# A change to a kernel

A Trainium2 kernel in raw Bass. Each change is traced through the code before it is run; then its result is given, and at the end why.

## The inputs

The reference program's inputs, by name, type and shape:

~~~text
x: float32 [2, 256, 256]
ctx_1024: float32 [2, 4096, 256]
mask_BxS2_bk0: bool [2, 4096]
mask_BxS2_ik0: int32 [2, 4096]
L0_xattn_Wq: float32 [256, 256]
L0_xattn_bq: float32 [256]
L0_xattn_Wk: float32 [256, 256]
L0_xattn_bk: float32 [256]
L0_xattn_Wv: float32 [256, 256]
L0_xattn_bv: float32 [256]
L0_xattn_Wo: float32 [256, 256]
L0_xattn_bo: float32 [256]
L0_attn_scale1: float32 [256]
L0_attn_scale2: float32 [256]
L0_attn_gamma: float32 [256]
L0_attn_qkv_w: float32 [768, 256]
L0_attn_proj_w: float32 [256, 256]
L0_attn_proj_b: float32 [256]
L0_attn_conv1_w: float32 [512, 256]
L0_attn_conv1_b: float32 [512]
L0_attn_conv2_w: float32 [256, 512]
L0_attn_conv2_b: float32 [256]
L0_ffn_w1_w: float32 [1024, 256]
L0_ffn_w1_s: float32 [1024]
L0_ffn_w2_w: float32 [1024, 256]
L0_ffn_w2_s: float32 [1024]
L0_ffn_h1_w: float32 [1024, 1024]
L0_ffn_h1_s: float32 [1024]
L0_ffn_h2_w: float32 [1024, 1024]
L0_ffn_h2_s: float32 [1024]
L0_ffn_w3_w: float32 [256, 1024]
L0_ffn_w3_s: float32 [256]
L1_xattn_Wq: float32 [256, 256]
L1_xattn_bq: float32 [256]
L1_xattn_Wk: float32 [256, 256]
L1_xattn_bk: float32 [256]
L1_xattn_Wv: float32 [256, 256]
L1_xattn_bv: float32 [256]
L1_attn_Wq: float32 [256, 256]
L1_attn_Wk: float32 [256, 256]
L1_attn_Wv: float32 [256, 256]
L1_attn_gamma: float32 [1]
L1_ffn_gate_w: float32 [8, 256]
L1_ffn_w_gate: float32 [8, 128, 256]
L1_ffn_w_up: float32 [8, 128, 256]
L1_ffn_w_down: float32 [8, 256, 128]
L2_xattn_Wq: float32 [256, 256]
L2_xattn_bq: float32 [256]
L2_xattn_Wk: float32 [256, 256]
L2_xattn_bk: float32 [256]
L2_xattn_Wv: float32 [256, 256]
L2_xattn_bv: float32 [256]
L2_attn_W_k: float32 [256, 256]
L2_attn_W_v: float32 [256, 256]
L2_attn_W_o: float32 [256, 256]
L2_ffn_router_w: float32 [256, 8]
L2_ffn_router_b: float32 [8]
L2_ffn_routed_w1: float32 [8, 256, 128]
L2_ffn_routed_w3: float32 [8, 256, 128]
L2_ffn_routed_w2: float32 [8, 128, 256]
L2_ffn_shared_w1: float32 [2, 256, 128]
L2_ffn_shared_w3: float32 [2, 256, 128]
L2_ffn_shared_w2: float32 [2, 128, 256]
L3_xattn_q_w: float32 [256, 256]
L3_xattn_q_b: float32 [256]
L3_xattn_k_w: float32 [256, 256]
L3_xattn_k_b: float32 [256]
L3_xattn_v_w: float32 [256, 256]
L3_xattn_v_b: float32 [256]
L3_attn_Wq: float32 [256, 256]
L3_attn_Wk: float32 [256, 256]
L3_attn_Wv: float32 [512, 256]
L3_attn_Wg: float32 [512, 256]
L3_attn_Wo: float32 [256, 512]
L3_attn_gnorm_w: float32 [128]
L3_ffn_wq: float32 [256, 256]
L3_ffn_bq: float32 [256]
L3_ffn_wk: float32 [256, 256]
L3_ffn_bk: float32 [256]
L3_ffn_wv: float32 [256, 256]
L3_ffn_bv: float32 [256]
L3_ffn_wo: float32 [256, 256]
L3_ffn_bo: float32 [256]
L3_ffn_ln1_g: float32 [256]
L3_ffn_ln1_b: float32 [256]
L3_ffn_ln2_g: float32 [256]
L3_ffn_ln2_b: float32 [256]
L3_ffn_wr: float32 [256, 8]
L3_ffn_w1: float32 [8, 256, 1024]
L3_ffn_b1: float32 [8, 1024]
L3_ffn_w2: float32 [8, 1024, 256]
L3_ffn_b2: float32 [8, 256]
~~~

## The kernel

This version passes the check below. Parts that the changes do not touch are left out, as marked.

~~~python
import itertools
from contextlib import ExitStack
import numpy as np
import concourse.bass as bass
from concourse import mybir
ALU = mybir.AluOpType
ACT = mybir.ActivationFunctionType
F32 = mybir.dt.float32
BF16 = mybir.dt.bfloat16
U8 = mybir.dt.uint8
I32 = mybir.dt.int32
AX = mybir.AxisListType.X
T = 512
# ... lines 14 to 17 left out
PACK = {
    "c": [("ident", 128), ("triu", 128), ("iota8", 32), ("ones", 128)],
    "s0": [("Wq", 512), ("Wk", 512), ("Wv", 512), ("Wo", 512), ("bq", 2), ("bk", 2), ("bv", 2), ("bo", 256)],
    "s1": [("qkv", 1536), ("proj", 512), ("conv1", 1024), ("conv2", 1024), ("s1", 2), ("s2", 2),
           ("gamma", 256), ("pb", 256), ("c1b", 4), ("c2b", 256), ("bd16", 128)],
    "s2": [("w1", 2048), ("w2", 2048), ("w3", 2048), ("w1s", 8), ("w2s", 8), ("h1s", 8), ("h2s", 8), ("w3s", 256)],
    "s2h": [(f"h{i}", 1024) for i in range(16)],
    "s3": [("Wq", 512), ("Wk", 512), ("Wv", 512), ("bq", 2), ("bk", 2), ("bv", 256)],
    "s4": [("Wq", 512), ("Wk", 512), ("Wv", 512), ("gamma", 1)],
    "s5": [("gate", 16), ("esel", 1024)] + [(f"{k}{e}", 256) for e in range(8) for k in ("g", "u", "d")],
    "s6": [("Wq", 512), ("Wk", 512), ("Wv", 512), ("bq", 2), ("bk", 2), ("bv", 256)],
# ... lines 29 to 35 stand in the diff
            ("g1", 2), ("b1n", 2), ("g2", 256), ("b2n", 256), ("wr", 16), ("b1", 64), ("b2", 256), ("dsel", 128),
            ("iota", 128)],
    "s11e": [(f"{k}{e}", 2048) for e in range(8) for k in ("w1_", "w2_")],
}
def places():
    at, where, span = 0, {}, {}
    for stage, entries in PACK.items():
        start = at
        for name, cols in entries:
            where[stage, name] = (at - start, cols)
# ... lines 46 to 48 left out
WHERE, SPAN, TOTAL = places()
class Silent:
    def then_inc(self, *a):
        return self
    def op(self, *a, **k):
        return self
    wait_ge = dma_start = matmul = transpose = activation = copy = mul = op
    tensor_scalar = tensor_tensor = tensor_copy = tensor_reduce = reciprocal = op
    memset = bn_stats = bn_aggr = scalar_tensor_tensor = op
class Program:
    def __init__(self, name, e, semaphore, at):
        self.name, self.e, self.semaphore, self.at = name, e, semaphore, at
        self.count, self.seen, self.latest = {}, {}, None
    def inc(self, what, *point, by=1):
        what = f"{self.name}_{what}"
        self.count[what] = self.count.get(what, 0) + by
        assert self.at.get(point, (what,))[0] == what, point
        self.latest = self.at[point] = (what, self.count[what])
        return self.semaphore(what), by
    def lands(self, what, *point):
        return self.inc(what, *point, by=16)
    def end(self, stage):
        self.at["end", self.name, stage] = self.latest
    def wait_ge(self, *points):
        need = {}
        for p in points:
            if p is None:
                continue
            what, value = self.at.get(p, (None, 0))
            assert what or type(self.e) is Silent, p
            if value > max(self.seen.get(what, 0), need.get(what, 0)):
                need[what] = value
        for what, value in need.items():
            self.seen[what] = value
            self.e.wait_ge(self.semaphore(what), value)
    def wait_last(self):
        what, value = self.latest
# ... lines 86 to 88 left out
class Banks:
    def __init__(self, has):
        self.has, self.busy, self.rings = has, {}, []
    def ring(self, *slots):
        self.rings.append(Ring(self, slots))
        return self.rings[-1]
# ... lines 95 to 98 left out
    def of(self, *use):
        return self.has.get(use, (0, 1))
class Ring:
    def __init__(self, banks, slots):
        self.banks, self.slots, self.i = banks, slots, 0
    def take(self, use, *gone):
        slot = self.slots[self.i % len(self.slots)]
        self.i += 1
        before = [p for b in slot for p in self.banks.busy.get(b, ())]
        for b in slot:
            self.banks.busy[b] = gone
        assert self.banks.has.setdefault(use, slot) == slot, use
        return slot[0], before
def mm(te, o, pairs, first=True, final=True):
    n = len(pairs)
    for k, (l, r) in enumerate(pairs):
        last = te.matmul(o, l, r, start=first and k == 0, stop=final and k == n - 1, skip_group_check=True)
    return last
def mat(a, kt):
    return a.rearrange("p (k o) -> p k o", k=kt)
def tok(i):
    return slice(i * 128, i * 128 + 128)
def up8(a):
    return a.unsqueeze(2).to_broadcast([128, 4, 8])
def perceiver(nc, pack, x_in, ctx_n, ctx_t, mask0, mask1, rows9, out):
    with ExitStack() as ctx:
        def sb(name, shape, dt=F32):
            return ctx.enter_context(nc.sbuf_tensor(name, shape, dt))
        PS = ctx.enter_context(nc.psum_tensor("PS", [128, 8, 512], F32))
        CT = sb("CT", [128, 2, 8192])
        CN = sb("CN", [128, 64, 256])
        X = sb("X", [128, 4, 256])
        H = sb("H", [128, 4, 256])
        HT = sb("HT", [128, 2, 512])
        CST = sb("CST", [128, SPAN["c"][1]])
        SM = sb("SM", [128, 1200])
        AR = sb("AR", [128, 15640])
        CNf = CN[:].rearrange("p a b -> p (a b)")
        CTf = CT[:].rearrange("p a b -> p (a b)")
        Hf = H[:].rearrange("p a b -> p (a b)")
# ... lines 139 to 143 left out
        def view(base, off, *shape):
            n = int(np.prod(shape))
            a = base[:, off:off + n]
            if len(shape) == 2:
                a = a.rearrange("p (a b) -> p a b", b=shape[1])
            if len(shape) == 3:
                a = a.rearrange("p (a b c) -> p a b c", b=shape[1], c=shape[2])
            if len(shape) == 4:
                a = a.rearrange("p (a b c d) -> p a b c d", b=shape[1], c=shape[2], d=shape[3])
            return a
# ... lines 154 to 156 left out
        def sm(*shape):
            n = int(np.prod(shape))
            a = view(SM, sm_at[0], *shape)
            sm_at[0] += n
            assert sm_at[0] < 1150
            return a
        def placed(stage, base, off, first=None, end=None):
# ... lines 164 to 168 left out
            got = {}
# ... lines 170 to 178 left out
        banks = Banks(has)
        PB = banks.ring((0,), (1,), (2,), (3,), (4,), (5,))
        def bank(*use):
            return PS[:, banks.of(*use)[0], :]
# ... lines 183 to 196 left out
        def norm_dve(dv, s, src, dst, mv, rs, *points, name="h"):
            ve = dv.e
            dv.wait_ge(*points)
# ... lines 200 to 206 left out
        def stats_dve(dv, s, src, st, mv, i, name, *points):
            dv.wait_ge(*points)
            dv.e.bn_stats(st[:, i, :], src[:, i, :]).then_inc(*dv.inc("norm", name + "_st", s, i))
            dv.wait_ge((name + "_st", s, i))
            dv.e.bn_aggr(mv[:, i, :], st[:, i, :]).then_inc(*dv.inc("norm", name + "_mv", s, i))
        def norm_act(ac, s, rs, name="h"):
# ... lines 213 to 218 left out
        def rms_act(ac, s, name, src, junk, ss, rs, *points):
            for i in range(4):
                ac.wait_ge(*points[i])
                ac.e.activation(junk[:, i, :], src[:, i, :], ACT.Square, accum_out=ss[:, i:i + 1]).then_inc(
# ... lines 223 to 225 left out
        def rms_dve(dv, s, name, src, dst, ss, rs):
# ... lines 227 to 231 left out
            for i in range(4):
                dv.wait_ge((name + "_rs", s))
                ve.tensor_scalar(dst[:, i, :], src[:, i, :], rs[:, i:i + 1], None, ALU.mult).then_inc(
                    *dv.inc("norm", name, s, i))
        def turn_pe(pe, s, name, src, rows, gone):
            for i in range(4):
                b, before = PB.take((name, s, i), *gone(i))
                pe.wait_ge(*before, (rows, s, i), ("cst",))
                pe.e.transpose(PS[:, b, 0:128], src[:, i, 0:128], ident)
                pe.e.transpose(PS[:, b, 128:256], src[:, i, 128:256], ident).then_inc(
                    *pe.inc("turned", name + "_ps", s, i))
        def turn_out(pr, s, name, dst, which):
            for i in range(which, 4, 2):
                pr.wait_ge((name + "_ps", s, i))
                copy = pr.e.copy if which else pr.e.tensor_copy
                copy(dst[:, :, tok(i)], bank(name, s, i)[:, 0:256].rearrange("p (k t) -> p k t", k=2)).then_inc(
                    *pr.inc("turn", name, s, i))
        def turn_all(pe, s, name, src, rows):
            turn_pe(pe, s, name, src, rows, lambda i: [(name, s, i)])
        def add_row_pool(pl, s, row, *points):
            for i in range(4):
                pl.wait_ge(*points)
                pl.e.tensor_tensor(X[:, i, :], X[:, i, :], row, ALU.add).then_inc(*pl.inc("row", "row", s, i))
        def add_x_dve(dv, s, i, use, *points):
            dv.wait_ge(*points)
            dv.e.tensor_tensor(X[:, i, :], bank(*use)[:, 0:256], X[:, i, :], ALU.add).then_inc(*dv.inc("x", "x", s, i))
# ... lines 258 to 268 stand in the diff
        md9 = nc.dram_tensor("mask_row", (2, KEYS), BF16, kind="Internal").ap()
        KEY_JOBS = [(b, m, c) for b in range(2) for m in range(2) for c in range(8)]
        JOBS = {}
# ... lines 272 to 278 stand in the diff
                upto[kind] += 1
        assert upto == {"k": 32, "v": 32}, upto
        def job_halves(kind, n):
            if kind == "k":
                b2, m, c = KEY_JOBS[n]
                s0 = b2 * KEYS + c * 512
                return [(slice(0, 512), [(Wk9[:, kt, tok(m)], CT[:, kt, s0:s0 + 512])], kt == 0, kt == 1)
# ... lines 286 to 310 stand in the diff
                ac.wait_ge(("job_ps", kind, n), ("stored", kind, n - 2) if n > 1 else ("v_ones",))
                ac.e.copy(v[:, :, :, 0:16], ps.rearrange("p (y h r) -> p y h r", y=2, r=16)).then_inc(
                    *ac.inc("keys", "job", kind, n))
        def jobs_act(ac, jobs):
            for kind, n in jobs:
                job_act(ac, kind, n)
# ... lines 317 to 323 stand in the diff
            pl.wait_last()
            ge.tensor_tensor(r, r, p[:, 0, :], ALU.subtract).then_inc(*pl.inc("split", "rest", 9, n))
            pl.wait_last()
            ge.tensor_copy(p[:, 1, :], r).then_inc(*pl.inc("split", "p1", 9, n))
            pl.wait_last()
            ge.tensor_tensor(p[:, 2, :], r, p[:, 1, :], ALU.subtract).then_inc(*pl.inc("split", "p2", 9, n))
# ... lines 330 to 337 left out
        def jobs_pool(pl, place, *points):
            for kind, n in JOBS[place]:
                if kind == "k":
                    pl.wait_ge(*points)
                job_pool(pl, kind, n)
        def job_sp(sp, kind, n):
            if kind == "k":
                b2, m, c = KEY_JOBS[n]
                sp.wait_ge(("p2", 9, n))
                sp.e.dma_start(kd9[:, b2, m * 128:m * 128 + 128, c * 512:c * 512 + 512].rearrange("s p t -> p s t"),
                               KP9[n % 2]).then_inc(*sp.lands(f"k_out{n % 2}", "stored", kind, n))
            else:
                sp.wait_ge(("job", kind, n))
                sp.e.dma_start(vd9[:, n // 16, n % 16, :], VS9[n % 2]).then_inc(
                    *sp.lands(f"v_out{n % 2}", "stored", kind, n))
        def jobs_sp(sp, *places):
            for place in places:
                for kind, n in JOBS[place]:
                    job_sp(sp, kind, n)
# ... lines 357 to 398 left out
        def xattn(s, W, scale, places, masked):
            sm_begin()
            rs_n, st, mv = sm(4), sm(4, 6), sm(4, 2)
            Wq, Wk, Wv = (mat(W[k], 2) for k in ("Wq", "Wk", "Wv"))
# ... lines 403 to 405 left out
            OT, CX = HT, Hf.rearrange("p (k t) -> p k t", k=2)
# ... lines 407 to 411 left out
            def pe_part(pe):
# ... lines 413 to 451 left out
                src, Wf, ready = OT, Wv, [("ot", s, i) for i in range(4)]
                if project:
# ... lines 454 to 458 left out
                    src, Wf, ready = CX, mat(W["Wo"], 2), [("cx", s, m) for m in range(2)]
# ... lines 460 to 499 left out
                        ve.tensor_reduce(mxc[:, i, c:c + 1], o, AX, ALU.max).then_inc(*dv.inc("score", "mxc", s, i, c))
# ... lines 501 to 683 left out
                ve.tensor_copy(KV1[:, i, 256:512], bank("kv", 1, i)[:, 256:512]).then_inc(*dv.inc("proj", "v", 1, i))
# ... lines 685 to 690 left out
                ve.tensor_copy(c, ps[:, 128:129]).then_inc(*dv.inc("mixed", "ksum", 1, b2, m))
# ... lines 692 to 697 left out
                ve.tensor_scalar(t, ps[:, 256:512], 1e-6, None, ALU.add).then_inc(*dv.inc("mixed", "den", 1, b2, m))
# ... lines 699 to 708 left out
                ve.tensor_tensor(y, y, HB1[:, i, :], ALU.add).then_inc(*dv.inc("proj", "yh", 1, i))
# ... lines 710 to 749 left out
            ge.tensor_tensor(W1["pb"], W1["pb"], W1["gamma"], ALU.mult).then_inc(*pl.inc("row", "pbg", 1))
# ... lines 751 to 753 left out
                ge.tensor_tensor(HB1[:, i, :], H[:, i, :], W1["pb"], ALU.add).then_inc(*pl.inc("row", "hb", 1, i))
# ... lines 755 to 765 left out
        for name, cols in PACK["s2"]:
# ... lines 767 to 979 left out
        def logits_dve(dv, s, lg, row=None):
# ... lines 981 to 1122 left out
        COLS = (0, 1, 2, 0, 1, 0)
# ... lines 1124 to 1139 left out
        def split_done(*key):
            return [("p0", *key), ("p1", *key), ("p2", *key)]
# ... lines 1142 to 1155 left out
        def attention(s, QP, KP, VP, CTX, PT, RC, dsel, scale, ready, AO=None, BD=None, free=None):
            P1, ST = banks.ring((0,), (1,)), banks.ring((2, 3, 4, 5))
            R = len(PT)
# ... lines 1159 to 1188 left out
            def dve_part(dv):
                ve = dv.e
                for what, u in attention_steps():
# ... lines 1192 to 1195 left out
                    if what == "fold":
                        ps, r = bank("fold", s, u), RC[:, u % 2, :]
# ... lines 1198 to 1230 left out
        def values_dve(dv, s, VP, row=None):
# ... lines 1232 to 1235 left out
                    dv.e.tensor_copy(by_head(VP[:, n, :]), p).then_inc(*dv.inc("proj", "v", s, n))
# ... lines 1237 to 1251 left out
        def pe_7(pe):
# ... lines 1253 to 1260 left out
            for g in range(4):
                pe.wait_ge(("sq", 7, g))
                te.matmul(PS[:, banks.of("q", 7, g)[0], :], W7["nsel"], SQ7[:, g, :], start=False, stop=True,
                          skip_group_check=True).then_inc(*pe.inc("proj", "n_ps", 7, g))
# ... lines 1265 to 1296 left out
        def act_7(ac):
# ... lines 1298 to 1303 left out
            for g in range(4):
                ac.wait_ge(("qp", 7, g))
                ac.e.activation(KP7[:, g, :], bank("q", 7, g), ACT.Identity, scale=W7["rows"][:, 2:3],
                                bias=W7["rows"][:, 3:4]).then_inc(*ac.inc("proj", "kp", 7, g))
# ... lines 1308 to 1319 left out
        def sync_7(sp):
            se = sp.e
            after(sp, 7)
            se.dma_start(*w8_load).then_inc(*sp.lands("w8", "w", 8))
# ... lines 1324 to 1338 left out
        def dve_8(dv):
# ... lines 1340 to 1356 left out
            ve.tensor_reduce(den8, R8, AX, ALU.add).then_inc(*dv.inc("route", "den", 8))
# ... lines 1358 to 1363 left out
        def act_8(ac):
# ... lines 1365 to 1368 left out
            ac.e.activation(ex8, ex8, ACT.Exp).then_inc(*ac.inc("route", "ex", 8))
# ... lines 1370 to 1376 left out
        def sync_8(sp):
            after(sp, 8)
            sp.e.dma_start(*w8_late).then_inc(*sp.lands("w8b", "late", 8))
            jobs_sp(sp, "b8")
            for q in range(4):
                sp.wait_ge(*[("stored", "v", n) for n in range(16)])
                sp.e.dma_start(CNf[:, 2304 * q:2304 * q + 2304], vd9[:, 0, 4 * q:4 * q + 4, :]).then_inc(
# ... lines 1384 to 1390 stand in the diff
        o = 12288
        RT9 = [view(AR, o + 512 * k, 512) for k in range(2)]
        CX9 = [view(AR, o + 1024 + 256 * k, 256) for k in range(2)]
# ... lines 1394 to 1456 stand in the diff
                pe.wait_ge(*before, *ht_all(9))
                mm(te, PS[:, b, :], [(Wq9[:, kt, tok(m)], HT[:, kt, :]) for kt in range(2)]).then_inc(
# ... lines 1459 to 1465 stand in the diff
                    turn_rows(n)
# ... lines 1467 to 1499 stand in the diff
            ve = dv.e
            after(dv, 9)
            ve.tensor_copy(IDB9, ident).then_inc(*dv.inc("fill", "idb", 9))
            ve.memset(MM9, 0.0).then_inc(*dv.inc("fill", "mm0", 9))
            dv.wait_ge(("mm0", 9))
# ... lines 1505 to 1516 stand in the diff
                dv.wait_ge(("mm_hi", 9, n))
                ve.tensor_tensor(MM9[:, a, :, 98], mxs9[:, a, :], MM9[:, a, :, 97], ALU.subtract).then_inc(
                    *dv.inc("best", "mm_lo", 9, n))
            def turn_rows(n):
# ... lines 1521 to 1530 stand in the diff
                    best(n, k)
                if what == "best_rows":
                    best_rows(n)
                if what == "turn_rows":
# ... lines 1535 to 1541 stand in the diff
                        x = X[:, 2 * b2 + i, 16 * h:16 * h + 16]
                        dv.wait_ge(("ri", 9, n), ("row", 9, 3))
                        ve.scalar_tensor_tensor(out=x, in0=ps[:, i, 0:16], scalar=ri9[:, n, i:i + 1], in1=x, op0=ALU.mult,
                                                op1=ALU.add).then_inc(*dv.inc("mixed", "fin", 9, n))
                    if h == 15:
                        x_done(dv, 9, 2 * b2, ("fin", 9, n))
                        x_done(dv, 9, 2 * b2 + 1, ("fin", 9, n))
            dv.end(9)
        def act_9(ac):
            ae = ac.e
            begin_act(ac, 9, s9_rs)
            warm(ac, ACT.Exp)
# ... lines 1554 to 1574 stand in the diff
                split_p2_pool(pl, (9, "q", m), QP9[:, 2, m, :], RT9[m], QP9[:, 1, m, :])
            pl.wait_last()
            add_row_pool(pl, 9, W9["bv"], *h_all(9))
            for place in ("b9", "s9", "heads"):
                jobs_pool(pl, place)
            pl.end(9)
        W10, w10_load = placed("s10", CNf, 0)
        def sync_9(sp):
            se = sp.e
            def fetch(n, *points):
                b2, h = HEADS[n]
                k = n % 4
                out = [("stored", "k", 16 * b2 + 8 * (h // 8) + c) for c in range(8)]
                for r, part in enumerate(ROWS):
                    sp.wait_ge(*out, *points)
                    se.dma_start(KSL[k][16 * r:16 * r + 16], kd9[part, b2, 16 * h:16 * h + 16, :]).then_inc(
                        *sp.lands(f"fetch{k}", "fetched", n))
                sp.wait_ge(("mask_out",))
                se.dma_start(KSL[k][96:97], md9[b2:b2 + 1, :]).then_inc(*sp.lands(f"fetch{k}", "fetched", n))
                if n < 4:
# ... lines 1595 to 1623 stand in the diff
        sm_begin()
        s10_rs = sm(4)
        ss10, rr10 = sm(4, 4), sm(4, 4)
        RQ, RK = view(CTf, 0, 2, 512), view(CTf, 1024, 2, 512)
# ... lines 1628 to 1635 left out
        def two(a):
            return a.rearrange("p (b t) -> p b t", b=2)
        def pe_10(pe):
# ... lines 1639 to 1657 left out
            for b2, h in bh:
# ... lines 1659 to 1664 left out
                z.then_inc(*pe.inc("score", "at_ps", 10, b2, h))
            for i in range(4):
# ... lines 1667 to 1672 left out
                z.then_inc(*pe.inc("mixed", "o_ps", 10, i))
# ... lines 1674 to 1686 left out
        def dve_10(dv):
# ... lines 1688 to 1691 left out
            for n, (a, s, dst, sc, m) in enumerate(turned10):
                dv.wait_ge(("ra_ps", n), ("rot", n - 1) if n else None)
                ve.tensor_tensor(two(tA), two(bank("ra", n)), cos, ALU.mult).then_inc(*dv.inc("rotate", "ra", n))
                dv.wait_ge(("rb_ps", n))
                ve.tensor_tensor(two(tB), two(bank("rb", n)), sin, ALU.mult).then_inc(*dv.inc("rotate", "rb", n))
# ... lines 1697 to 1699 left out
                ve.tensor_scalar(dst[:, m, :], tA, sc, None, ALU.mult).then_inc(*dv.inc("rotate", "rot", n))
            for b2, h in bh:
                dv.wait_ge(("at_ps", 10, b2, h))
                ve.tensor_tensor(AT10[:, 4 * b2 + h, :].rearrange("p (j t) -> p j t", j=2),
                                 bank("at", 10, b2, h).rearrange("p (j t) -> p j t", j=2), dec10[:, :, h, :],
                                 ALU.mult).then_inc(*dv.inc("score", "at", 10, b2, h))
# ... lines 1706 to 1731 left out
        def act_10(ac):
            ae = ac.e
# ... lines 1734 to 1910 left out
                ve.tensor_tensor(QP11[:, g, cols], QP11[:, g, cols], bank("best", 11, u)[:, 0:256], ALU.add).then_inc(
                    *dv.inc("best", "mq", 11, u))
# ... lines 1913 to 2012 left out
        def act_11(ac):
            ae = ac.e
# ... lines 2015 to 2029 left out
            for what, e in expert_steps():
# ... lines 2031 to 2035 left out
                if what == "hidden":
                    for m in range(4):
                        ac.wait_ge(("hh_ps", e, 1), ("yy_ps", e - 2) if e > 1 else None)
                        ae.activation(HH11[p][:, 4 + m, :], bank("hh", e, 1)[:, tok(m)], ACT.Relu,
                                      bias=W11["b1"][:, e * 8 + 4 + m:e * 8 + 5 + m]).then_inc(
# ... lines 2041 to 2045 left out
        def pool_11(pl):
            ge = pl.e
# ... lines 2048 to 2055 left out
        def sync_11(sp):
            se = sp.e
# ... lines 2058 to 2117 left out
        def sync_program(sp):
# ... lines 2119 to 2131 left out
            sp.e.dma_start(out.rearrange("b (i p) d -> p (b i) d", p=128), X[:]).then_inc(*sp.lands("out", "out"))
# ... lines 2133 to 2140 left out
        def _(eng):
            sync_program(Program("sp", eng, semaphore, at))
        @block.tensor
        def _(eng):
            tensor_program(Program("pe", eng, semaphore, at))
        @block.vector
        def _(eng):
            vector_program(Program("dve", eng, semaphore, at))
        @block.scalar
        def _(eng):
            scalar_program(Program("act", eng, semaphore, at))
        @block.gpsimd
        def _(eng):
# ... lines 2154 to 2173 left out
def _constants():
# ... lines 2175 to 2180 left out
    c["bd16"] = np.kron(np.eye(8), np.ones((16, 16))).astype(np.float32)
    c["bd32"] = np.kron(np.eye(4), np.ones((32, 32))).astype(np.float32)
    ds = np.zeros((128, 128), np.float32)
    for j in range(4):
        ds[32 * j + 16, 32 * j:32 * j + 32] = 1.0
    c["dsel"] = ds
    p = np.arange(128)
    p = p % 32
    c["nsel"] = np.where((p[:, None] < 16) & ((p[None, :] == 16) | (p[None, :] == 17))
# ... lines 2190 to 2195 stand in the diff
    c["esel"] = esel.reshape(128, 1024)
    inv = (1.0 / np.float32(10000.0) ** (np.arange(0, 64, 2, dtype=np.float32) / np.float32(64))).astype(np.float32)
    ang = (np.arange(256, dtype=np.float32)[None, :] * inv[:, None]).astype(np.float32)
    cos, sin = np.cos(ang).astype(np.float32), np.sin(ang).astype(np.float32)
    c["cos"] = np.concatenate([cos, cos, cos, cos])
    c["sin"] = np.concatenate([-sin, sin, -sin, sin])
    gam = (1.0 - np.exp2(-5.0 - np.arange(4, dtype=np.float32))).astype(np.float32)
# ... lines 2203 to 2206 left out
def _pack(a):
    R = _rows_to_partitions
# ... lines 2209 to 2213 left out
    L = "L0_xattn_"
    put("s0", Wq=R(a[L + "Wq"]), Wk=R(a[L + "Wk"].T), Wv=R(a[L + "Wv"]), Wo=R(a[L + "Wo"]), bq=_col(a[L + "bq"]),
        bk=_col(a[L + "bk"]), bv=_col(a[L + "bv"]), bo=_row(a[L + "bo"]))
    L = "L0_attn_"
    put("s1", qkv=R(a[L + "qkv_w"].T), proj=R(a[L + "proj_w"].T), conv1=R(a[L + "conv1_w"].T),
        conv2=R(a[L + "conv2_w"].T), s1=_col(a[L + "scale1"]), s2=_col(a[L + "scale2"]), gamma=_row(a[L + "gamma"]),
        pb=_row(a[L + "proj_b"]), c1b=_col(a[L + "conv1_b"]), c2b=_row(a[L + "conv2_b"]))
    L = "L0_ffn_"
# ... lines 2222 to 2227 left out
    for st, L in (("s3", "L1_xattn_"), ("s6", "L2_xattn_")):
        put(st, Wq=R(a[L + "Wq"].T), Wk=R(a[L + "Wk"]), Wv=R(a[L + "Wv"].T), bq=_col(a[L + "bq"]),
            bk=_col(a[L + "bk"]), bv=_row(a[L + "bv"]))
    L = "L1_attn_"
    put("s4", Wq=R(a[L + "Wq"].T), Wk=R(a[L + "Wk"].T), Wv=R(a[L + "Wv"].T),
        gamma=np.broadcast_to(a[L + "gamma"].reshape(1, 1), (128, 1)))
    L = "L1_ffn_"
# ... lines 2235 to 2237 left out
    L = "L2_attn_"
    put("s7", Wkp=R(_pad_out(a[L + "W_k"].T)), Wk=R(a[L + "W_k"].T), Wvp=R(_pad_out(a[L + "W_v"].T)),
        Wo=_pad_in(a[L + "W_o"].T))
    L = "L2_ffn_"
# ... lines 2242 to 2245 left out
    L = "L3_xattn_"
    put("s9", Wq=R(a[L + "q_w"].T), Wk=R(a[L + "k_w"].T), Wv=R(a[L + "v_w"].T), bq=_col(a[L + "q_b"]),
        bk=_col(a[L + "k_b"]), bv=_row(a[L + "v_b"]))
    L = "L3_attn_"
    def swap(w):
        return np.ascontiguousarray(w.reshape(4, 2, 32, 256)[:, ::-1]).reshape(256, 256)
    put("s10", Wq=R(a[L + "Wq"].T), Wqs=R(swap(a[L + "Wq"]).T), Wk=R(a[L + "Wk"].T), Wks=R(swap(a[L + "Wk"]).T),
        Wv=R(a[L + "Wv"].T), Wg=R(a[L + "Wg"].T), Wo=R(a[L + "Wo"].T), gn=_row(a[L + "gnorm_w"]))
    L = "L3_ffn_"
    bk = _pad_out(a[L + "bk"].reshape(1, 256)).reshape(16, 32)
    bk[:, 16] = 1.0
    b2 = np.zeros((128, 256), np.float32)
    b2[:8] = a[L + "b2"]
    put("s11", Wq=R(_pad_out(a[L + "wq"])), Wk=R(_pad_out(a[L + "wk"])), Wv=R(a[L + "wv"]), Wo=_pad_in(a[L + "wo"]),
        bq=_col(_pad_out(a[L + "bq"].reshape(1, 256))), bk=_col(bk), bv=_row(a[L + "bv"]), bo=_row(a[L + "bo"]),
# ... lines 2261 to 2265 left out
    for stage, entries in PACK.items():
        for name, cols in entries:
            o, _ = WHERE[stage, name]
# ... lines 2269 to 2298 left out
~~~

## The check

Each version is built for the chip and then run in the instruction-level simulator with its race detector on. The run must end, and the outputs must be finite and agree with the reference within bounds. A version can fail by a data race, a semaphore race, a deadlock, NaN or inf, wrong values, a read of memory that it has not written, or a refusal by the build. The simulator fills memory that was never written with NaN and refuses most reads of bytes that still belong to an earlier tile. The race detector takes semaphore waits and drains, with what follows from them, as order. Queue order serves between TensorE's matmuls and transposes, except in the row-tile case below; on another engine it does not order a compute instruction's write after an earlier compute instruction's read, whatever the distance. It also counts as data races, when nothing orders them, two engines on one PSUM bank and 32-partition quadrant, reads included; two matmuls from different row tiles of one tiling mode into one bank and quadrant; and two Pool instructions in which different Q7 cores both read or both write the same 16 partitions, the cores being counted from each operand's start partition. A wait on an engine's compute instruction covers its earlier compute instructions. Most reads of SBUF or PSUM bytes last written under another tensor's name are refused, padding included.

## Change 1, to the kernel above

~~~diff
--- before.py
+++ after.py
@@ -29,7 +29,8 @@
     "s7": [("Wkp", 1024), ("Wk", 512), ("Wvp", 1024), ("Wo", 1024), ("bd32", 128), ("nsel", 128),
            ("dsel", 128), ("rows", 4)],
     "s8": [("rw", 16), ("rb", 32), ("esel", 1024)] + [(f"{k}{e}", 256) for e in range(10) for k in ("g", "u", "d")],
-    "s9": [("Wq", 512), ("Wk", 512), ("Wv", 512), ("bq", 2), ("bk", 2), ("bv", 256), ("sum17", 17)],
+    "s9": [("Wq", 512), ("Wk", 512), ("Wv", 512), ("bq", 2), ("bk", 2), ("bv", 256), ("sum17", 17),
+           ("select", 288)],
     "s10": [("Wq", 512), ("Wqs", 512), ("Wk", 512), ("Wks", 512), ("Wv", 1024), ("Wg", 1024), ("Wo", 1024),
             ("gn", 128), ("cos", 256), ("sin", 256), ("decay", 2048)],
     "s11": [("Wq", 1024), ("Wk", 1024), ("Wv", 512), ("Wo", 1024), ("bq", 4), ("bk", 4), ("bv", 256), ("bo", 256),
@@ -258,11 +259,11 @@
             x_done(dv, s, i, ("x", s, i))
         W9, w9_load = placed("s9", CNf, 9216)
         o = 9216 + SPAN["s9"][1]
-        KR9 = [view(CNf, o + 512 * k, 512) for k in range(5)]
-        KP9 = [view(CNf, o + 2560 + 768 * k, 768).bitcast(BF16).rearrange("p (s t) -> p s t", s=3) for k in range(2)]
-        VS9f = CNf[:, o + 4096:o + 5248]
+        KR9 = [view(CNf, o + 512 * k, 512) for k in range(4)]
+        KP9 = [view(CNf, o + 2048 + 768 * k, 768).bitcast(BF16).rearrange("p (s t) -> p s t", s=3) for k in range(2)]
+        VS9f = CNf[:, o + 3584:o + 4736]
         VS9 = [VS9f[:, 576 * k:576 * k + 576] for k in range(2)]
-        MI9, MB9 = view(CNf, o + 5248, 64).bitcast(I32), view(CNf, o + 5312, 32).bitcast(BF16)
+        MI9, MB9 = view(CNf, o + 4736, 64).bitcast(I32), view(CNf, o + 4800, 32).bitcast(BF16)
         Wq9, Wk9, Wv9 = mat(W9["Wq"], 2), mat(W9["Wk"], 2), mat(W9["Wv"], 2)
         kd9 = nc.dram_tensor("k_parts", (3, 2, 256, KEYS), BF16, kind="Internal").ap()
         vd9 = nc.dram_tensor("v_ones", (128, 2, 16, 576), F32, kind="Internal").ap()
@@ -272,7 +273,7 @@
         upto = {"k": 0, "v": 0}
         for place, kinds in (("b1", "kvkv"), ("s1a", "v"), ("s1b", "vv"), ("s1c", "v"), ("b2", "kv"), ("b3", "kv"),
                              ("b4", "kv"), ("b5", "kvk"), ("b6", "kvkv"), ("b7", "kvk"), ("s7", "v"), ("b8", "kvkv"),
-                             ("b9", "kkk"), ("s9", "vvvvvkkkvkvkv"), ("heads", "vvvvvvvvkkkkkkkkkkk")):
+                             ("b9", "vv"), ("s9", "kkkvvv"), ("heads", "kv" * 8 + "vvv" + "k" * 8)):
             JOBS[place] = []
             for kind in kinds:
                 JOBS[place].append((kind, upto[kind]))
@@ -286,25 +287,26 @@
                         for kt in range(2)]
             return [(slice(y * 256, y * 256 + 256), [(CT[:, kt, (2 * n + y) * 128:(2 * n + y) * 128 + 128], Wv9[:, kt, :])
                                                      for kt in range(2)], True, True) for y in range(2)]
-        def job_half_pe(pe, kind, n, half, b, *points):
+        def job_half_pe(pe, ring, kind, n, half):
             cols, pairs, first, final = job_halves(kind, n)[half]
-            pe.wait_ge(*points, ("w", 9))
-            z = mm(pe.e, PS[:, b, cols], pairs, first, final)
+            if half == 0:
+                b, before = ring.take(("job", kind, n), ("job", kind, n))
+                pe.wait_ge(*before, ("w", 9))
+            z = mm(pe.e, bank("job", kind, n)[:, cols], pairs, first, final)
             if half:
                 z.then_inc(*pe.inc("keys", "job_ps", kind, n))
         def job_pe(pe, ring, kind, n):
-            b, before = ring.take(("job", kind, n), ("job", kind, n))
-            job_half_pe(pe, kind, n, 0, b, *before)
-            job_half_pe(pe, kind, n, 1, b)
+            for half in range(2):
+                job_half_pe(pe, ring, kind, n, half)
         def jobs_pe(pe, place):
             for kind, n in JOBS[place]:
                 job_pe(pe, PB, kind, n)
-        def job_act(ac, kind, n, ps=None):
-            ps = bank("job", kind, n) if ps is None else ps
+        def job_act(ac, kind, n):
+            ps = bank("job", kind, n)
             if kind == "k":
                 m = KEY_JOBS[n][1]
-                ac.wait_ge(("job_ps", kind, n), ("p2", 9, n - 5) if n > 4 else None)
-                ac.e.activation(KR9[n % 5], ps, ACT.Identity, bias=W9["bk"][:, m:m + 1]).then_inc(
+                ac.wait_ge(("job_ps", kind, n), ("p2", 9, n - 4) if n > 3 else None)
+                ac.e.activation(KR9[n % 4], ps, ACT.Identity, bias=W9["bk"][:, m:m + 1]).then_inc(
                     *ac.inc("keys", "job", kind, n))
             else:
                 v = VS9[n % 2].rearrange("p (y c) -> p y c", y=2)[:, :, 0:272].rearrange("p y (h r) -> p y h r", r=17)
@@ -317,7 +319,7 @@
         def job_pool(pl, kind, n):
             if kind == "v":
                 return
-            ge, r, p = pl.e, KR9[n % 5], KP9[n % 2]
+            ge, r, p = pl.e, KR9[n % 4], KP9[n % 2]
             pl.wait_ge(("job", kind, n), ("stored", kind, n - 2) if n > 1 else None)
             pl.wait_last()
             ge.tensor_copy(p[:, 0, :], r).then_inc(*pl.inc("split", "p0", 9, n))
@@ -1384,7 +1386,7 @@
                     *sp.lands(f"v_in{q}", "v_in", 0, q))
         sm_begin()
         s9_rs = sm(4)
-        MX9, mxs9, ri9 = sm(2, 2, 8), sm(2, 2), sm(32, 2)
+        MX9, mxs9, ri9 = sm(2, 2, 4), sm(2, 2), sm(32, 2)
         QS9 = view(AR, 0, 4096).bitcast(BF16).rearrange("p (h t) -> p h t", h=16)
         KSL = [view(AR, 4096 + 2048 * k, 2048).bitcast(BF16) for k in range(4)]
         QP9 = view(AR, 10240, 1536).bitcast(BF16).rearrange("p (s m t) -> p s m t", s=3, m=2)
@@ -1394,63 +1396,88 @@
         o += 1536
         MM9 = view(AR, o, 256).bitcast(BF16).rearrange("p (a i r) -> p a i r", a=2, i=2)
         IDB9 = view(AR, o + 256, 64).bitcast(BF16)
-        PT9 = [view(a, 0, 4, 256) for a in (Hf, HT[:].rearrange("p a b -> p (a b)"), AR[:, o + 320:o + 1344])]
+        PT9 = [view(a, 0, 4, 256) for a in (Hf, HT[:].rearrange("p a b -> p (a b)"), AR[:, 12288:13312],
+                                            AR[:, o + 320:o + 1344])]
+        SEL9 = W9["select"].bitcast(BF16).rearrange("p (o s r) -> p o s r", o=2, s=3)
         VP9b = [CTf[:, 8192 * (n // 14) + 288 * (n % 14):8192 * (n // 14) + 288 * (n % 14) + 288] for n in range(28)]
         VP9b += [VS9f[:, 288 * n:288 * n + 288] for n in range(4)]
-        qd9 = nc.dram_tensor("q_parts", (3, 256, 512), BF16, kind="Internal").ap()
         HEADS = [(b, h) for b in range(2) for h in range(16)]
-        V_LAST = max(n for n, (kind, j) in enumerate(JOBS["heads"]) if kind == "v")
+        jobs, HEAD_JOBS = list(JOBS["heads"]), []
+        for n in range(21):
+            at_steps = ((1, 2), (5, 6)) if n < 6 else ((2, 6),)
+            HEAD_JOBS.append([(*jobs.pop(0), *two) for two in at_steps])
+        assert not jobs
+        V_LAST = max(n for n, given in enumerate(HEAD_JOBS) for job in given if job[0] == "v")
         def start_steps():
             jobs = list(JOBS["s9"])
-            for _ in range(6):
+            for _ in range(2):
                 yield ("job", *jobs.pop(0))
-            for u in range(24):
-                yield "best", u // 16, u % 16
-                if u % 3 == 2 and jobs:
+            for u in range(12):
+                if u in (0, 1, 3, 5):
+                    yield "select", (u + 1) // 2, 0
+                if u > 5 and jobs:
                     yield ("job", *jobs.pop(0))
-                if u == 15:
+                yield "best", u // 8, u % 8
+                if u == 7:
                     yield "best_rows", 0, 0
-                if u == 18:
+                if u == 9:
                     yield "turn_rows", 0, 0
             assert not jobs
         def head_steps():
             for n in range(32):
                 for s in range(8):
-                    i, u = 8 * n + s, 16 * n + 2 * s + 24
+                    i = 8 * n + s
                     yield "score", n, s
-                    if u < 512:
-                        yield "best", u // 16, u % 16
+                    if i + 12 < 256:
+                        yield "best", (i + 12) // 8, (i + 12) % 8
                     if s == 4 and n + 1 < 32:
                         yield "best_rows", n + 1, 0
                     if s == 3 and n:
                         yield "finish", n - 1, 0
                     if s == 5 and n + 1 < 32:
                         yield "turn_rows", n + 1, 0
-                    if s > 5 and n < len(JOBS["heads"]):
-                        yield "job", n, s - 6
-                    if i > 1:
+                    if n < len(HEAD_JOBS):
+                        for kind, j, *two in HEAD_JOBS[n]:
+                            if s in two:
+                                yield ("half", "job")[two.index(s)], kind, j
+                    if i % 2 and i > 2:
+                        yield "mix", (i - 3) // 8, (i - 3) % 8
                         yield "mix", (i - 2) // 8, (i - 2) % 8
-                    if u < 512:
-                        yield "best", u // 16, u % 16 + 1
             yield "mix", 31, 6
             yield "mix", 31, 7
             yield "finish", 31, 0
-        P9, PR9, ST9 = banks.ring((0,), (1,)), banks.ring((2,), (3,), (4,), (5,)), banks.ring((2, 3), (4, 5))
+        BP9, SR9 = banks.ring((0, 1), (2, 3)), banks.ring((4,), (5,), (6,))
+        PB4 = banks.ring((2,), (3,), (7,), (6,))
+        def selected(g):
+            return [8 * (g // 2) + 2 * k + g % 2 for k in range(4)]
         def pe_9(pe):
             te = pe.e
             begin_pe(pe, 9)
             def best(n, u):
                 b2, h = HEADS[n]
-                b, before = P9.take(("best", 9, n, u), ("best", 9, n, u))
-                pe.wait_ge(*before, ("fetched", n), ("q_in",))
-                te.matmul(PS[:, b, :], QS9[0:97, h, tok(2 * b2 + u // 8)],
-                          KSL[n % 4][0:97, (u % 8) * 512:(u % 8) * 512 + 512], start=True, stop=True,
-                          skip_group_check=True).then_inc(*pe.inc("best", "best_ps", 9, n, u))
+                b, before = BP9.take(("best", 9, n, u), ("best", 9, n, u))
+                pe.wait_ge(*before, ("fetched", n), ("ones_row",), ("qs", h))
+                for y in range(2):
+                    c = 2 * (u % 4) + y
+                    z = te.matmul(PS[:, b + y, :], QS9[0:97, h, tok(2 * b2 + u // 4)],
+                                  KSL[n % 4][0:97, c * 512:c * 512 + 512], start=True, stop=True, skip_group_check=True)
+                z.then_inc(*pe.inc("best", "best_ps", 9, n, u))
             def turn_rows(n):
-                pb = PS[:, 6 + n % 2, 256:384].bitcast(BF16)
-                pe.wait_ge(("mm_lo", 9, n), ("idb", 9), ("fin", 9, n - 2) if n > 1 else None)
+                b, before = SR9.take(("rows", n), ("mrow", 9, n))
+                pb = PS[:, b, 0:128].bitcast(BF16)
+                pe.wait_ge(*before, ("mm_lo", 9, n), ("idb", 9))
                 te.transpose(pb[:, 0:128], MM9[:, n % 2, 0, :], IDB9)
                 te.transpose(pb[:, 128:256], MM9[:, n % 2, 1, :], IDB9).then_inc(*pe.inc("turned", "row_ps", 9, n))
+            def select(g):
+                m, odd = g // 2, g % 2
+                got = [PB4.take(("sel", h), ("qs", h)) for h in selected(g)]
+                pe.wait_ge(*[p for _, before in got for p in before], *split_done(9, "q", m))
+                for s in range(3):
+                    for k, (b, _) in enumerate(got):
+                        r = slice(32 * k, 32 * k + 32)
+                        z = te.matmul(PS[0:96, b, :], SEL9[r, odd, s, :], QP9[r, s, m, :], start=s == 0, stop=s == 2,
+                                      skip_group_check=True)
+                z.then_inc(*pe.inc("proj", "sel_ps", g))
             turn_all(pe, 9, "ht", H, "h")
             for m in range(2):
                 b, before = PB.take(("q", 9, m), ("r", 9, "q", m))
@@ -1459,7 +1486,9 @@
                     *pe.inc("proj", "q_ps", 9, m))
             for what, n, k in start_steps():
                 if what == "job":
-                    job_pe(pe, PR9, n, k)
+                    job_pe(pe, SR9, n, k)
+                if what == "select":
+                    select(n)
                 if what == "best":
                     best(n, k)
                 if what == "turn_rows":
@@ -1467,33 +1496,36 @@
             for what, n, k in head_steps():
                 if what == "score":
                     b2, h = HEADS[n]
-                    b, before = ST9.take(("st", 9, n, k), ("e", 9, n, k))
-                    pe.wait_ge(*before, ("mrow", 9, n))
-                    for y in range(4):
-                        z = te.matmul(PS[:, b + y // 2, (y % 2) * 256:(y % 2) * 256 + 256],
-                                      KSL[n % 4][0:99, (4 * k + y) * 128:(4 * k + y) * 128 + 128],
-                                      QS9[0:99, h, b2 * 256:b2 * 256 + 256], start=True, stop=True, skip_group_check=True)
-                    z.then_inc(*pe.inc("score", "st_ps", 9, n, k))
+                    for y in range(2):
+                        b, before = SR9.take(("st", 9, n, k, y), ("e", 9, n, k, y))
+                        pe.wait_ge(*before, ("mrow", 9, n))
+                        for z in range(2):
+                            c = 4 * k + 2 * y + z
+                            last = te.matmul(PS[:, b, z * 256:z * 256 + 256], KSL[n % 4][0:99, c * 128:c * 128 + 128],
+                                             QS9[0:99, h, b2 * 256:b2 * 256 + 256], start=True, stop=True,
+                                             skip_group_check=True)
+                        last.then_inc(*pe.inc("score", "st_ps", 9, n, k, y))
                 if what == "best":
                     best(n, k)
-                if what == "job":
-                    job_half_pe(pe, *JOBS["heads"][n], k, 7 - n % 2, ("mrow", 9, n + 1))
+                if what in ("half", "job"):
+                    job_half_pe(pe, SR9, n, k, what == "job")
                 if what == "turn_rows":
                     turn_rows(n)
                 if what == "finish":
-                    pe.wait_ge(("cx", 9, n))
+                    b, before = SR9.take(("fin", n), ("fin", 9, n))
+                    pe.wait_ge(*before, ("cx", 9, n))
                     for i in range(2):
-                        z = te.matmul(PS[:, 6 + n % 2, 384 + 17 * i:401 + 17 * i], CX9[n % 2][:, tok(i)], W9["sum17"],
-                                      start=True, stop=True, skip_group_check=True)
+                        z = te.matmul(PS[:, b, 17 * i:17 * i + 17], CX9[n % 2][:, tok(i)], W9["sum17"], start=True,
+                                      stop=True, skip_group_check=True)
                     z.then_inc(*pe.inc("mixed", "fin_ps", 9, n))
                 if what == "mix":
                     b2, h = HEADS[n]
-                    taken = ("job", *JOBS["heads"][n - 1]) if 0 < n <= len(JOBS["heads"]) else ("mrow", 9, n)
-                    pe.wait_ge(("e", 9, n, k), taken, ("v_in", 0, k // 2) if b2 == 0 else ("v_in", 1))
+                    pe.wait_ge(("e", 9, n, k, 0), ("e", 9, n, k, 1), ("cx", 9, n - 1) if n else None,
+                               ("v_in", 0, k // 2) if b2 == 0 else ("v_in", 1))
                     for y in range(4):
                         v = VP9b[4 * k + y] if b2 else VP9[:, 4 * k + y, :]
-                        z = te.matmul(PS[32 * y:32 * y + 32, 6 + n % 2, 0:256], v[:, 17 * h:17 * h + 32],
-                                      PT9[(8 * n + k) % 3][:, y, :], start=k == 0, stop=k == 7, skip_group_check=True)
+                        z = te.matmul(PS[32 * y:32 * y + 32, 7, 0:256], v[:, 17 * h:17 * h + 32],
+                                      PT9[(8 * n + k) % 4][:, y, :], start=k == 0, stop=k == 7, skip_group_check=True)
                     z.then_inc(*pe.inc("mixed", "mix", 9, n, k))
             pe.end(9)
         def dve_9(dv):
@@ -1505,12 +1537,13 @@
             ve.memset(MM9[:, :, :, 96], 1.0).then_inc(*dv.inc("fill", "mm", 9))
             norm_dve(dv, 9, X, H, xmv, s9_rs, *x_norm(9))
             def best(n, u):
+                b = banks.of("best", 9, n, u)[0]
                 dv.wait_ge(("best_ps", 9, n, u), ("mxs", 9, n - 2) if n > 1 else None)
-                ve.tensor_reduce(MX9[:, n % 2, u // 8, u % 8:u % 8 + 1], bank("best", 9, n, u), AX, ALU.max).then_inc(
-                    *dv.inc("best", "best", 9, n, u))
+                ve.tensor_reduce(MX9[:, n % 2, u // 4, u % 4:u % 4 + 1], PS[:, b:b + 2, :].rearrange("p a b -> p (a b)"), AX,
+                                 ALU.max).then_inc(*dv.inc("best", "best", 9, n, u))
             def best_rows(n):
                 a = n % 2
-                dv.wait_ge(("best", 9, n, 15))
+                dv.wait_ge(("best", 9, n, 7))
                 ve.tensor_reduce(mxs9[:, a, :], MX9[:, a], AX, ALU.max).then_inc(*dv.inc("best", "mxs", 9, n))
                 dv.wait_ge(("mxs", 9, n), ("mm", 9), ("row_ps", 9, n - 2) if n > 1 else None)
                 ve.tensor_copy(MM9[:, a, :, 97], mxs9[:, a, :]).then_inc(*dv.inc("best", "mm_hi", 9, n))
@@ -1521,10 +1554,11 @@
                 b2, h = HEADS[n]
                 dv.wait_ge(("row_ps", 9, n))
                 ve.tensor_copy(QS9[96:99, h, b2 * 256:b2 * 256 + 256],
-                               PS[:, 6 + n % 2, 256:384].bitcast(BF16)[96:99, :]).then_inc(*dv.inc("turn", "mrow", 9, n))
+                               bank("rows", n)[:, 0:128].bitcast(BF16)[96:99, :]).then_inc(*dv.inc("turn", "mrow", 9, n))
             turn_out(dv, 9, "ht", HT, 0)
             for m in range(2):
                 split_r_dve(dv, (9, "q", m), bank("q", 9, m), RT9[m], W9["bq"][:, m:m + 1], 0.25, ("q_ps", 9, m))
+            for m in range(2):
                 split_d_dve(dv, (9, "q", m), QP9[:, 0, m, :], RT9[m])
             for what, n, k in itertools.chain(start_steps(), head_steps()):
                 if what == "best":
@@ -1535,7 +1569,7 @@
                     turn_rows(n)
                 if what == "finish":
                     b2, h = HEADS[n]
-                    ps = PS[:, 6 + n % 2, 384:418].rearrange("p (i r) -> p i r", i=2)
+                    ps = bank("fin", n)[:, 0:34].rearrange("p (i r) -> p i r", i=2)
                     dv.wait_ge(("fin_ps", 9, n))
                     ve.reciprocal(ri9[:, n, :], ps[:, :, 16]).then_inc(*dv.inc("mixed", "ri", 9, n))
                     for i in range(2):
@@ -1554,21 +1588,28 @@
             turn_out(ac, 9, "ht", HT, 1)
             for m in range(2):
                 split_p0_act(ac, (9, "q", m), QP9[:, 0, m, :], RT9[m])
+            for m in range(2):
                 split_p1_act(ac, (9, "q", m), QP9[:, 1, m, :], RT9[m])
             for what, n, k in start_steps():
                 if what == "job":
                     job_act(ac, n, k)
+                if what == "select":
+                    for h in selected(n):
+                        ac.wait_ge(("sel_ps", n))
+                        ae.copy(QS9[0:96, h, :], bank("sel", h)[0:96, :]).then_inc(*ac.inc("proj", "qs", h))
             for what, n, k in head_steps():
                 if what == "score":
-                    b, i = banks.of("st", 9, n, k)[0], 8 * n + k
-                    ac.wait_ge(("st_ps", 9, n, k), ("mix", 9, (i - 3) // 8, (i - 3) % 8) if i > 2 else None)
-                    ae.activation(PT9[i % 3], PS[:, b:b + 2, :].rearrange("p a (c q) -> p (a c) q", c=2),
-                                  ACT.Exp).then_inc(*ac.inc("exp", "e", 9, n, k))
-                if what == "job" and k == 1:
-                    job_act(ac, *JOBS["heads"][n], PS[:, 7 - n % 2, :])
+                    i = 8 * n + k
+                    for y in range(2):
+                        ac.wait_ge(("st_ps", 9, n, k, y), ("mix", 9, (i - 4) // 8, (i - 4) % 8) if i > 3 else None)
+                        ae.activation(PT9[i % 4][:, 2 * y:2 * y + 2, :],
+                                      bank("st", 9, n, k, y).rearrange("p (c q) -> p c q", c=2), ACT.Exp).then_inc(
+                            *ac.inc("exp", "e", 9, n, k, y))
+                if what == "job":
+                    job_act(ac, n, k)
                 if what == "mix" and k == 7:
                     ac.wait_ge(("mix", 9, n, 7), ("fin_ps", 9, n - 2) if n > 1 else None)
-                    ae.copy(CX9[n % 2], PS[:, 6 + n % 2, 0:256]).then_inc(*ac.inc("mixed", "cx", 9, n))
+                    ae.copy(CX9[n % 2], PS[:, 7, 0:256]).then_inc(*ac.inc("mixed", "cx", 9, n))
             end_act(ac, 9)
         def pool_9(pl):
             for m in range(2):
@@ -1595,29 +1636,25 @@
                     se.dma_start(KSL[k][97:99].bitcast(F32), rows9[1:3, 0:2048]).then_inc(
                         *sp.lands(f"fetch{k}", "fetched", n))
             after(sp, 9)
-            se.dma_start(view(AR, 0, 4096)[96:97], rows9[0:1, :]).then_inc(*sp.lands("q_in", "q_in"))
+            se.dma_start(view(AR, 0, 4096)[96:97], rows9[0:1, :]).then_inc(*sp.lands("ones_row", "ones_row"))
             fetch(0)
+            jobs_sp(sp, "b9")
             fetch(1)
-            sp.wait_ge(*split_done(9, "q", 0), *split_done(9, "q", 1))
-            for s in range(3):
-                se.dma_start(qd9[s].rearrange("(m p) t -> p m t", p=128), QP9[:, s]).then_inc(*sp.lands("q_out", "q_out"))
-            for r, s in enumerate(COLS):
-                sp.wait_ge(("q_out",))
-                se.dma_start(QS9[16 * r:16 * r + 16], qd9[s].rearrange("(h d) t -> d h t", d=16)).then_inc(
-                    *sp.lands("q_in", "q_in"))
+            jobs_sp(sp, "s9")
             fetch(2)
-            jobs_sp(sp, "b9", "s9")
             for what, n, k in head_steps():
-                if what == "score" and k == 0 and n + 3 < 32:
-                    fetch(n + 3, ("st_ps", 9, n - 1, 7) if n else None)
-                if what == "job" and k == 1:
-                    job_sp(sp, *JOBS["heads"][n])
-                    if n == V_LAST:
+                if what == "score" and k == 0:
+                    if n + 3 < 32:
+                        fetch(n + 3, ("st_ps", 9, n - 1, 7, 1) if n else ("sel_ps", 3))
+                    if 0 < n <= len(HEAD_JOBS):
+                        for kind, j, *_ in HEAD_JOBS[n - 1]:
+                            job_sp(sp, kind, j)
+                    if n == V_LAST + 1:
                         sp.wait_ge(*[("stored", "v", j) for j in range(16, 32)])
                         for t, count in ((0, 14), (14, 14), (28, 4)):
                             dst = (CTf[:, 0:4032], CTf[:, 8192:12224], VS9f)[t // 14]
-                            se.dma_start(dst, vd9.rearrange("p b j c -> p b (j c)")[:, 1, 288 * t:288 * t + 288 * count]).then_inc(
-                                *sp.lands("v_in1", "v_in", 1))
+                            src = vd9.rearrange("p b j c -> p b (j c)")[:, 1, 288 * t:288 * t + 288 * count]
+                            se.dma_start(dst, src).then_inc(*sp.lands("v_in1", "v_in", 1))
                 if what == "mix" and (n, k) == (15, 7):
                     sp.wait_ge(("mix", 9, 15, 7))
                     se.dma_start(*w10_load).then_inc(*sp.lands("w10", "w", 10))
@@ -2190,6 +2227,12 @@
                          & (np.arange(128)[:, None] // 32 == np.arange(128)[None, :] // 32), -0.5, 0.0).astype(np.float32)
     c["rows"] = np.stack([p != 17, p == 17, p != 16, p == 16], axis=1).astype(np.float32)
     c["sum17"] = (p[:, None] == np.arange(17)[None, :]).astype(np.float32)
+    sel = np.zeros((4, 2, 16, 2, 3, 6, 16), np.uint16)
+    for r, part in enumerate((0, 1, 2, 0, 1, 0)):
+        for odd in range(2):
+            for d in range(16):
+                sel[:, odd, d, odd, part, r, d] = 0x3F80
+    c["select"] = np.ascontiguousarray(sel.reshape(128, 576)).view(np.float32)
     esel = np.zeros((128, 8, 128), np.float32)
     for e in range(8):
         esel[e, e, :] = 1.0
~~~

### Trace

1. Inventory, in diff order.
 - `PACK["s9"]` gains `select` (288 columns).
 - `KR9` goes from 5 slots to 4; `KP9`, `VS9f`, `MI9` and `MB9` move down 512 columns relative to `o`.
 - `JOBS` is redealt over `b9`, `s9` and `heads`.
 - `job_half_pe` takes from a ring. `job_act` and `job_pool` use `n % 4`.
 - `MX9` is (2,2,4). `PT9` has four slots. `SEL9` is new. `qd9` is gone. `HEAD_JOBS` and new step generators appear, with rings `BP9` (0,1)/(2,3), `SR9` 4,5,6 and `PB4` 2,3,7,6.
 - PE: two-bank `best`, row-tiled `select`, half scores, and mix fixed in bank 7.
 - DVE and ACT follow; ACT copies `qs` into `QS9`.
 - SP: `ones_row` replaces `q_in`, and store jobs are issued one head later, after the fetch.
 - Host constant `select`.

2. Space in `CNf`. The s9 entries sum to 1536+2+2+256+17+288 = 2101, so o = 11317 (any rounding is in left-out lines). The end is o+4800+32 = 16149 of 16384, and the old layout ended at 16373. It fits, and `W10` ends at 7808.

3. Is the selection matrix right? Partition 32k+16·odd+d, plane `odd`, part s, column 16r+d holds bf16 one where COLS[r] = s. `selected(g)` gives head 8m+2k+odd, whose rows in the m tile start at 16(2k+odd) = 32k+16·odd. Output row 16r+d therefore receives part COLS[r] of that head. Only one s contributes per row, so the fp32 sum is an exact bf16 value. `SEL9[r, odd, s, :]` is 32×96 and `QP9[r, s, m, :]` is 32×512, both bf16 and both starting at 32k.

4. Do row tiles collide in `select`? Each k takes its own bank from `PB4`: 2, 3, 7, 6. Four takes per call on a four-slot ring keep k on the same bank in every call. The Trainium skill's PSUM page puts the collision on different row tiles in one bank and quadrant; here one bank sees one row tile. `start=s == 0` opens each bank's own group. `sel_ps` sits on the last matmul, and the wait covers the earlier ones.

5. `QS9` readiness. `best(0,·)` waits `("qs", 0)` from select 0, emitted at u = 0 ahead of it, and `("ones_row",)` for row 96. `best(1,·)` starts at u = 8 and needs head 1, which is in `selected(1)`. Rows 97 and 98 come from `mrow`, and scores wait for that. All four selects are in before u = 6, so later heads are filled too.

6. Overlays. `KSL[3]` is AR 10240..12288, over `QP9`; `fetch(3, ("sel_ps", 3))` follows every PE read of it, and those selects waited on `split_done` of both m. `PT9[2]` is AR 12288..13312, which is `RT9`. The first exp into it is on ACT after the `qs` copies, whose `sel_ps` follows p0, p1 and p2. `CX9` starts at 13312, clear of it.

7. PSUM. Mix in bank 7 follows `("cx", 9, n - 1)`; for n = 0 the e waits cover the ACT `qs` copies, which come earlier in ACT's queue. Banks 0 to 3 pass through `BP9.take`, whose busy list includes earlier `PB4` users. Scores, rows, fin and jobs share `SR9`, with release points for each use. Two `start=True` matmuls at disjoint columns of a bank clear only bits, and neither region is accumulated again. `PT9` reuse waits for mix i-4.

8. Job counts. k before heads: b1 2, b2 to b4 3 (5), b5 2 (7), b6 2 (9), b7 2 (11), b8 2 (13), s9 3 = 16. v before heads: 2+4+3+1+2+1+1+2+2+3 = 21. Heads adds "kv"·8 + "vvv" + "k"·8: 16 k and 11 v, so both reach 32 and the assert holds.

9. `HEAD_JOBS`. n = 0..5 take two jobs each (indices 0..11); n = 6..20 take one each (indices 12..26). 12+15 = 27, so `assert not jobs` holds. Index 18, the last v, is at n = 12, so `V_LAST` = 12. Indices 19..26, which are k24..k31, fall at n = 13..20. k31 is in `HEAD_JOBS[20]`.

10. `v_in1` at n = 13 overwrites CT tokens 0..4031. k0..k15 ended in s9, and v31 is stored before it. The remaining k24..k31 read tokens from 4096 up in both kt planes. No overlap.

11. When does SP store each key job relative to the fetch that needs it? At `score`, k == 0, the order is `fetch(n + 3, ...)` and only then `for kind, j, *_ in HEAD_JOBS[n - 1]: job_sp(sp, kind, j)`.
 - n = 1: fetch(4) needs k0..k7, long stored. Then k16 and v21 are stored.
 - n = 5: fetch(8) needs k8..k15, all from b8/s9 and earlier.
 - n = 13: fetch(16), head (1,0), needs k16..k23. k23 is index 14, at n = 8, stored by SP at n = 9. Good.
 - n = 21: fetch(24). `HEADS[24]` = (1,8), so `out` is 16+8·1+c = k24..k31.

12. Is k31 stored before that? `HEAD_JOBS[19]` (k30) is stored at n = 20. `HEAD_JOBS[20]` (k31) is stored at SP's n = 21, below the fetch call. The fetch executes `sp.wait_ge(*out, *points)`, which includes `("stored", "k", 31)`.

13. Could that wait be dropped or met otherwise? k31 lands on `k_out1`, the 16th odd key store, value 16·16 = 256. Before it only k1..k29 (15 stores) reach 240. `seen` cannot hold 256, since no earlier fetch asked for any of k24..k31. The point itself is recorded by `lands` in `job_sp`, so the wait gets its real value. Only this SP stream issues `job_sp` for k31. The previous code issued its last head job at n = 18, ahead of fetch(24) at n = 21; the new deal plus the one-head delay removes that margin.

14. Consequence. SP blocks at n = 21 on a DMA that stands later in its own program. `best(24, ·)` on PE waits `("fetched", 24)` and never starts; the other engines run dry behind it. No timing alters this.

15. Other waits on the late stores: v23 at n = 2 needs `stored v21`, issued at SP's n = 1 after `st_ps` of head 0; v31 at n = 12 needs v29, stored at n = 11. `KR9` reuse waits on `p2` of n-4 from Pool. These make progress.

16. Weighing: the self-wait at fetch(24) is certain on every schedule. No race, unwritten read or illegal operand showed up in the printed lines before it. The forecast is a deadlock, with SP waiting for `("stored", "k", 31)`.

Verdict before the run: it deadlocks (chance of passing: 3 in 100).

### Result

The version deadlocked.

~~~text
DeadlockException: Deadlock detected!
simulate(): machine quiescent with 17 timeline(s) still parked — deadlock:
  core 0 I-11908: parked on SemWait { wait: SyncWait { sync_type: semaphore, id: 102, ant_name: Some("pe_score"), wait_mode: sem_ge_imm, wait_value: Some(205), wait_reg: None }, receive_overhead_ns: 4 }
  core 0 I-13485: parked on SemWait { wait: SyncWait { sync_type: semaphore, id: 130, ant_name: Some("act_keys"), wait_mode: sem_ge_imm, wait_value: Some(50), wait_reg: None }, receive_overhead_ns: 8 }
  core 0 I-375: parked on SemWait { wait: SyncWait { sync_type: semaphore, id: 102, ant_name: Some("pe_score"), wait_mode: sem_ge_imm, wait_value: Some(212), wait_reg: None }, receive_overhead_ns: 0 }
  core 0 I-4062: parked on SemWait { wait: SyncWait { sync_type: semaphore, id: 130, ant_name: Some("act_keys"), wait_mode: sem_ge_imm, wait_value: Some(50), wait_reg: None }, receive_overhead_ns: 12 }
  core 0 I-9497: parked on SemWait { wait: SyncWait { sync_type: semaphore, id: 103, ant_name: Some("pe_mixed"), wait_mode: sem_ge_imm, wait_value: Some(162), wait_reg: None }, receive_overhead_ns: 7 }
[cut]
~~~

## Trying a fix

The cut message shows a stall in head 6, before the one in steps 11 to 14. By job counts, `act_keys` 50 is job 37 + 13: k22, in `HEAD_JOBS[6]`. From n = 6, `((2, 6),)` takes one of three `SR9` banks at s = 2. At s = 3 two score halves take the others, and `finish` takes the job's bank, so PE waits for ACT's copy of k22. That copy needs `job_ps`, which PE issues only at s = 6. `pe_score` 205 and 212 differ by seven, fitting ACT at score (6,4,0) and SP's `fetch(10)` at (6,7,1); `pe_mixed` 162 is likely DVE's `fin_ps`. A repair must allow at most two takes between halves; (5, 6) does, as heads 0 to 5 show. The store of k31 must also precede `fetch(24)`, or step 12's deadlock follows.

~~~diff
--- before.py
+++ after.py
@@ -1405,5 +1405,5 @@
         jobs, HEAD_JOBS = list(JOBS["heads"]), []
         for n in range(21):
-            at_steps = ((1, 2), (5, 6)) if n < 6 else ((2, 6),)
+            at_steps = ((1, 2), (5, 6)) if n < 6 else ((5, 6),)
             HEAD_JOBS.append([(*jobs.pop(0), *two) for two in at_steps])
         assert not jobs
@@ -1645,9 +1645,9 @@
             for what, n, k in head_steps():
                 if what == "score" and k == 0:
-                    if n + 3 < 32:
-                        fetch(n + 3, ("st_ps", 9, n - 1, 7, 1) if n else ("sel_ps", 3))
                     if 0 < n <= len(HEAD_JOBS):
                         for kind, j, *_ in HEAD_JOBS[n - 1]:
                             job_sp(sp, kind, j)
+                    if n + 3 < 32:
+                        fetch(n + 3, ("st_ps", 9, n - 1, 7, 1) if n else ("sel_ps", 3))
                     if n == V_LAST + 1:
                         sp.wait_ge(*[("stored", "v", j) for j in range(16, 32)])
~~~

With (5, 6), only two score takes fall between the halves, so the next take of the job's bank comes after `job_ps`. SP now stores the previous head's jobs first; they need nothing from the coming fetch, and k31 is issued before `fetch(24)`. Job counts and `V_LAST` stay the same. The remaining risk is a race or wrong value in later heads or stage 10, which the stall kept from running. Chance of passing: 82 in 100.

The patched version passed the check.

The run confirms that the two hunks together remove the deadlock; neither was tested alone, and nothing was run on a chip. It is a cure: both waits now follow what they need. Given up are the spread of a single job's halves over s = 2 and s = 6, and `fetch(n + 3)` issued ahead of the previous head's stores. The limit of two takes holds for a job that takes its bank from the three of `SR9`. A bank from elsewhere would have its own limit, but none is idle here: banks 0 to 3 serve `BP9` and bank 7 the mixes.

## Why change 1 failed

`ring.take` returns the release points of the bank's last user, so with three slots the third take after a job's first half must come after its second half is issued. Before the change, head jobs used `7 - n % 2`, outside `PR9` and `ST9`. The second fault's rule: a queue must issue a DMA before it waits for it. The Trainium skill's page on debugging hangs names unsatisfiable waits as a cause, so a chip would hang too (not run).

The trace in hindsight. The outcome was reached by a wrong cause. The trace decided at step 12 on `fetch(24)` waiting for k31. That self-wait stands in the printed code, but it lies at SP's n = 21, and SP likely parks at n = 7; it was not run. The patched version removes it by issuing the stores first.

Step 14, "SP blocks at n = 21": PE stops in head 6. Step 15, "These make progress": not past head 6. Step 16, "certain on every schedule": that wait is never reached. Step 7 listed "release points for each use" but never ran the three slots across a split job.

To carry over. When a producer holds a ring slot across steps, count every take between its first and last instruction: if they reach the ring's length, its queue waits for a release it has yet to trigger.
